# A change to a kernel

A Trainium2 kernel in raw Bass. Each change is traced through the code before it is run; then its result is given, and at the end why.

## The inputs

From the reference program:

~~~python
kernel_name = 'mk_lm_tower_d1_tok_ids256_r4_1c4cf9'
~~~

The reference program's inputs, by name, type and shape:

~~~text
x: int32 [8, 256]
L0_tok_byte_embed: float32 [64, 32]
L0_tok_channel_embed: float32 [4, 32]
L0_tok_start_token: float32 [32]
L0_tok_in_w: float32 [64, 32]
L0_tok_in_b: float32 [64]
L0_tok_conv_w: float32 [6, 64, 64, 3]
L0_tok_conv_b: float32 [6, 64]
L0_tok_pw_w: float32 [6, 64, 64]
L0_tok_pw_b: float32 [6, 64]
L0_tok_out1_w: float32 [64, 64]
L0_tok_out1_b: float32 [64]
L0_tok_out2_w: float32 [64, 64]
L0_tok_out2_b: float32 [64]
L0_attn_Q: float32 [8, 64, 64]
L0_attn_E: float32 [8, 64, 64]
L0_ffn_ln1_w: float32 [64]
L0_ffn_ln2_w: float32 [64]
L0_ffn_wq: float32 [64, 64]
L0_ffn_wk: float32 [32, 64]
L0_ffn_wv: float32 [32, 64]
L0_ffn_wo: float32 [64, 64]
L0_ffn_router_w: float32 [8, 64]
L0_ffn_w1: float32 [8, 170, 64]
L0_ffn_w2: float32 [8, 64, 170]
L0_ffn_w3: float32 [8, 170, 64]
~~~

## The kernel

This version passes the check below. Parts that the changes do not touch are left out, as marked.

~~~python
import concourse.bass as bass
from concourse import mybir
from contextlib import ExitStack
import numpy as np
B, T, C, V, EMB = 8, 256, 64, 64, 32
LAYERS, TAPS, PAD = 6, 3, 64
HEADS = 8
NH, NKV, HD = 4, 2, 16
NE, HID, MAIN = 8, 170, 128
REM = HID - MAIN
PAIRS, TILES, P = 4, 16, 128
CH = NE + NE // 2
NEG = -1e30
ATT_SCALE, FFN_SCALE, HH_SCALE = 64.0, 16.0, 4.0
def tower(nc, x, tcn_w, tcn_b, out2_b, emb, in_b, attn_q, attn_e, qkv_w, wo_t, ln1, ln2, router,
          w1m, w1r, w3m, w3r, w2m, w2r, cos_t, sin_t, out):
    f32, f16, bf16, i32 = mybir.dt.float32, mybir.dt.float16, mybir.dt.bfloat16, mybir.dt.int32
    ALU = mybir.AluOpType
    ACT = mybir.ActivationFunctionType
    AX = mybir.AxisListType.X
    NBLK = 3 * LAYERS + LAYERS + 2
    ctx = ExitStack()
    with ctx:
        def sb(name, shape, dt=f32):
            return ctx.enter_context(nc.sbuf_tensor(name, shape, dt))
        def sem(name):
            return ctx.enter_context(nc.semaphore(name))
        bank = [ctx.enter_context(nc.psum_tensor(f"bank{i}", [P, 512], f32)) for i in range(8)]
        NW, NX = NBLK * P, 4 * (PAD + T)
# ... lines 30 to 54 left out
        L = sb("L", [P, TILES, V])
# ... lines 56 to 60 left out
        s2 = sb("s2", [P, 2, 4, 2, V])
        shl = sb("shl", [P, 2, 4, 4, V], f16)
# ... lines 63 to 71 left out
        RING = 6
# ... lines 73 to 84 left out
        NWO = NH * C + NH
# ... lines 86 to 118 left out
        ge = sqr[:, 0, :, :].rearrange("p a (i j) -> p a i j", j=NE)
        gt = sqr[:, 1, :, :].rearrange("p a (i j) -> p a i j", j=NE)
        lowidx = sb("lowidx", [P, NE, NE])
        gate = sb("gate", [P, TILES, NE])
        sil = qT[:, :, 3, :]
        moe = qst[:, :, :, :, :, :].rearrange("p a b c d e -> p (a b c d e)")[:, 0:4 * 2 * NE * C].bitcast(f32) \
            .rearrange("p (a e c) -> p a e c", a=4, e=NE)
        fin = L
        names = ["ld_tok", "ld_emb", "ld_tcn0", "ld_tcn1", "ld_attn", "ld_ffn", "ld_w1", "ld_w3", "ld_w2", "stored",
                 "gchain", "consts", "memz", "bd_zero", "vchain", "embc_ready", "table_ps", "table_ready",
                 "onehot_ready", "emb_ps", "x_ready", "conv_ps", "hid_ready", "out_gelu", "pw_ps", "pw_gelu", "out1_ps",
                 "logits_ps", "logits_read", "lsub_ready", "exp_ready", "lsum_ready", "ln_ready", "var_ready", "rstd_ready",
                 "s_ready", "shl_ready", "h_ready", "tr32_ps", "tr16_ps", "sTs_ready", "twice_ready", "bdT_ready", "bdS_ready",
                 "M_ps", "M_ready", "q_ps", "q_ready", "om_ps", "om_ready", "o_ps", "o_ready", "o_high", "o_low", "e_ps", "h2_ready",
                 "var2_ready", "rstd2_ready", "q1_ready", "rinv_ready", "hr_ready", "hsplit_ready", "trh_ps", "hTs_ready",
                 "qkv_ps", "rope_ready", "parts2_ready", "v_ready", "split_ready", "stk_ps", "stk_ready", "p1_ps", "max_ready",
                 "nms_ready", "nmT_ps", "nmT_ready", "p2_ps", "exp2_ready", "y_ps", "y_ready", "yT_ps", "yT_ready",
                 "wo_ps", "x2_ready", "ym_ready", "ss_ready", "r2_ready", "fs_ready", "fsplit_ready", "trf_ps", "fTs_ready",
                 "rt_ps", "rexp_in", "rexp_ready", "gate_ready", "a_ps", "b_ps", "sil_ready", "hh_ready", "w2_ps",
                 "mix_ready", "fin_ready", "wts_ready", "w1cast", "w2_scaled", "w2_cast", "hx_ready", "hi_ready", "lo_ready", "wt_zero_low", "wt_zero_high"]
        S = {n: sem(n) for n in names}
        QKV_BANK = (5, 5, 2, 0)
        STACK_B = {(0, 0): 6, (0, 1): 7, (2, 1): 8, (2, 2): 9, (3, 0): 10, (3, 1): 11, (4, 1): 12, (4, 2): 13,
                   (5, 0): 14, (5, 1): 15}
        GATE_STEPS = ((6, 7, 8), (12, 13, 14), (36, 37, 38), (39, 46, 47))
        def stack_bank(g):
            return g % 2 if g < 6 else 1
        block = ctx.enter_context(nc.Block())
        def xrows(half):
            return x[4 * half:4 * half + 4, 0:T - 1]
# ... lines 149 to 202 left out
        def _(pool):
            n = [0]
            def link(ins):
                n[0] += 1
                ins.then_inc(S["gchain"], 1)
                pool.wait_ge(S["gchain"], n[0])
            made = [0]
            def const(ins):
                made[0] += 1
                ins.then_inc(S["consts"], 1)
                pool.wait_ge(S["consts"], made[0])
# ... lines 214 to 255 left out
            def split(dst, src, ready):
                link(nc.gpsimd.tensor_copy(dst[:, :, 0, :], src))
                nc.gpsimd.tensor_tensor(dst[:, :, 1, :], src, dst[:, :, 0, :], ALU.subtract).then_inc(S[ready], 1)
            def inverse_root(dst, src, p, before, ready):
                g4 = slice(4 * p, 4 * p + 4)
                pool.wait_ge(S[before], p + 1)
                nc.gpsimd.tensor_tensor(stat[:, dst, g4], stat[:, src, g4], neghalf[:, 0:4], ALU.pow) \
                    .then_inc(S[ready], 1)
            def variance_root(p):
                inverse_root(4, 3, p, "var_ready", "rstd_ready")
            def first_split(p):
                pool.wait_ge(S["s_ready"], p + 1)
                if p >= 2:
                    pool.wait_ge(S["M_ps"], p - 1)
                split(shl[:, p % 2, :, 1:3, :], s2[:, p % 2, :, 0, :], "shl_ready")
            def first_h(p):
                g4 = slice(4 * p, 4 * p + 4)
                pool.wait_ge(S["ln_ready"], 1)
                nc.gpsimd.tensor_tensor(h[:, g4, :], L[:, g4, :], stat[:, 1, g4].unsqueeze(2)
                                        .to_broadcast([P, 4, V]), ALU.subtract).then_inc(S["h_ready"], 1)
            def variance2_root(p):
                inverse_root(12, 11, p, "var2_ready", "rstd2_ready")
            def square2_root(p):
                inverse_root(6, 5, p, "q1_ready", "rinv_ready")
            def second_split(p):
                pool.wait_ge(S["hr_ready"], p + 1)
                if p:
                    pool.wait_ge(S["trh_ps"], p)
                split(shlB[:, :, :, :], hrB[:, :, :], "hsplit_ready")
            def third_root(p):
                inverse_root(8, 7, p, "ss_ready", "r2_ready")
            def third_split(p):
                pool.wait_ge(S["fs_ready"], p + 1)
                if p >= 2:
                    pool.wait_ge(S["trf_ps"], p - 1)
                split(shl[:, p % 2, :, 1:3, :], s2[:, p % 2, :, 0, :], "fsplit_ready")
            def head_sum(b):
                pool.wait_ge(S["ym_ready"], 2 * b + 2)
                m = ym[:, b % 2, :, :, :]
                link(nc.gpsimd.tensor_tensor(m[:, :, 0:2, :], m[:, :, 0:2, :], m[:, :, 2:4, :], ALU.add))
                link(nc.gpsimd.tensor_tensor(m[:, :, 0, :], m[:, :, 0, :], m[:, :, 1, :], ALU.add))
                nc.gpsimd.tensor_tensor(x2[:, 2 * b:2 * b + 2, :], m[:, :, 0, :], xf[:, 2 * b:2 * b + 2, :],
                                        ALU.add).then_inc(S["x2_ready"], 1)
                pool.wait_ge(S["x2_ready"], b + 1)
            def both_rows(p):
                g4 = slice(4 * p, 4 * p + 4)
                nc.gpsimd.tensor_tensor(hx[:, g4, :], h[:, g4, :], x2[:, g4, :], ALU.add).then_inc(S["hx_ready"], 1)
                pool.wait_ge(S["hx_ready"], p + 1)
            def low_part(u):
                v, i = u // 3, u % 3
                pool.wait_ge(S["hi_ready"], u + 1)
                if v >= 3:
                    pool.wait_ge(S["w2_ps"], 4 * (v - 2))
                nc.gpsimd.tensor_tensor(hhx[:, v % 3, 1, i, :], hh[:, u % RING, :], hhx[:, v % 3, 0, i, :],
                                        ALU.subtract).then_inc(S["lo_ready"], 1)
                pool.wait_ge(S["lo_ready"], u + 1)
            pool.wait_ge(S["w2_scaled"], 2)
            for i, (dst, src) in enumerate(((w2h, w2s), (w2xh, w2x))):
                link(nc.gpsimd.tensor_copy(dst[:, 0, :, :], src))
                nc.gpsimd.tensor_tensor(dst[:, 1, :, :], src, dst[:, 0, :, :], ALU.subtract).then_inc(S["w2_cast"], 1)
                pool.wait_ge(S["w2_cast"], i + 1)
            variance_root(0)
            first_split(0)
            variance_root(1)
            def pair_parts(p):
                pool.wait_ge(S["rope_ready"], 1)
                pool.wait_ge(S["stk_ps"], 4 * (p - 1))
                r6 = rope[:, :, :].rearrange("p a (n e) -> p a n e", e=HD)
                t6 = rot[:, :, :].rearrange("p a (n e) -> p a n e", e=HD)
                d_ = qst[:, p % 2, :, :, :, :]
                q_, k_ = slice(0, 4), slice(4, 6)
                link(nc.gpsimd.tensor_copy(d_[:, :, :, 0, :], r6))
                link(nc.gpsimd.tensor_tensor(t6, r6, d_[:, :, :, 0, :], ALU.subtract))
                link(nc.gpsimd.tensor_copy(d_[:, :, q_, 3, :], t6[:, :, q_, :]))
                link(nc.gpsimd.tensor_copy(d_[:, :, k_, 1, :], t6[:, :, k_, :]))
                link(nc.gpsimd.tensor_tensor(d_[:, :, q_, 5, :], t6[:, :, q_, :], d_[:, :, q_, 3, :], ALU.subtract))
                link(nc.gpsimd.tensor_tensor(d_[:, :, k_, 2, :], t6[:, :, k_, :], d_[:, :, k_, 1, :], ALU.subtract))
                for i, (heads, dst, src) in enumerate(((q_, 1, 0), (q_, 2, 0), (q_, 4, 3), (k_, 3, 0), (k_, 5, 0),
                                                       (k_, 4, 1))):
                    nc.gpsimd.tensor_copy(d_[:, :, heads, dst, :], d_[:, :, heads, src, :]) \
                        .then_inc(S["parts2_ready"], 1)
                    pool.wait_ge(S["parts2_ready"], i + 1)
            def low_rows(g):
                pool.wait_ge(S["o_high"], g + 1)
                nc.gpsimd.tensor_tensor(oTx[:, g % 2, 1, :, :], oT[:, g % 2, :, :], oTx[:, g % 2, 0, :, :],
                                        ALU.subtract).then_inc(S["o_low"], 1)
                pool.wait_ge(S["o_low"], g + 1)
            for g in range(TILES):
# ... lines 344 to 346 left out
                if s == 0 and p + 1 < PAIRS:
                    first_split(p + 1)
                if g == 4:
                    first_h(0)
# ... lines 351 to 383 left out
        def _(act):
            def conv_gelu(l, p):
                act.wait_ge(S["conv_ps"], PAIRS * l + p + 1)
                if l:
                    act.wait_ge(S["pw_ps"], PAIRS * (l - 1) + p + 1)
                nc.scalar.activation(hid1[:, p, :], bank[p][:, 0:T], ACT.Gelu,
                                     bias=bt[:, l:l + 1]).then_inc(S["hid_ready"], 1)
            def pw_gelu(l, p):
                act.wait_ge(S["pw_ps"], PAIRS * l + p + 1)
                if l:
                    act.wait_ge(S["x_ready"], PAIRS * l + p + 1)
                nc.scalar.activation(hid2[:, p, :], bank[4 + p][:, 0:T], ACT.Gelu,
                                     bias=bt[:, LAYERS + l:LAYERS + l + 1]).then_inc(S["pw_gelu"], 1)
            def out_gelu(p):
                act.wait_ge(S["out1_ps"], p + 1)
                nc.scalar.activation(hid1[:, p, :], bank[p][:, 0:T], ACT.Gelu,
                                     bias=bt[:, 2 * LAYERS:2 * LAYERS + 1]).then_inc(S["out_gelu"], 1)
            act.wait_ge(S["ld_tcn0"], 64)
            for l in range(LAYERS - 1):
# ... lines 403 to 419 left out
            def exponentials(p):
                act.wait_ge(S["lsub_ready"], p + 1)
                if p >= 2:
                    act.wait_ge(S["lsum_ready"], p - 1)
                nc.scalar.activation(ex[:, p % 2, :, :], L[:, 4 * p:4 * p + 4, :], ACT.Exp) \
                    .then_inc(S["exp_ready"], 1)
            def chunk_rows(p):
                act.wait_ge(S["s_ready"], p + 1)
                act.wait_ge(S["consts"], 9)
                for src in range(2):
                    for dst in range(2):
                        sq = slice(64 * src, 64 * src + 64)
                        dq = slice(64 * dst, 64 * dst + 64)
                        o = bdS[dq, 8 * p:8 * p + 8, dq].rearrange("p (a cc) i -> p a cc i", cc=2)[:, :, src, :]
                        r = nc.scalar.copy(o, s2[sq, p % 2, :, dst, :])
                r.then_inc(S["bdS_ready"], 1)
            def rows_twice(p):
                act.wait_ge(S["shl_ready"], p + 1)
                nc.scalar.copy(shl[:, p % 2, :, 0:4:3, :], shl[:, p % 2, :, 1:3, :]) \
                    .then_inc(S["twice_ready"], 1)
            def turned_rows(p):
                act.wait_ge(S["tr32_ps"], p + 1)
                for hf in range(2):
                    q = slice(64 * hf, 64 * hf + 64)
                    r = nc.scalar.copy(bdT[q, 8 * p:8 * p + 8, q], bank[0][q, :].rearrange("p (a u) -> p a u", u=64))
                r.then_inc(S["bdT_ready"], 1)
                act.wait_ge(S["tr16_ps"], p + 1)
                nc.scalar.copy(sTs[:, 4 * p:4 * p + 4, :].rearrange("p a b -> p (a b)"),
                               bank[1][:, 0:256].bitcast(f16)).then_inc(S["sTs_ready"], 1)
            def outer_out(p):
                act.wait_ge(S["M_ps"], p + 1)
                for hf in range(2):
                    q = slice(64 * hf, 64 * hf + 64)
                    r = nc.scalar.copy(bdM[q, 2 * p:2 * p + 2, :, q],
                                       bank[1][q, 0:384].rearrange("p (b k j) -> p b k j", b=2, k=3))
                r.then_inc(S["M_ready"], 1)
            def q_out(p, a):
                act.wait_ge(S["q_ps"], 4 * p + a + 1)
                if p >= 2:
                    act.wait_ge(S["o_ps"], 4 * (p - 1))
                nc.scalar.mul(qT[:, p % 2, a, :], bank[2 + a % 2][:, :], 1.0 / ATT_SCALE).then_inc(S["q_ready"], 1)
            def o_out(g):
                act.wait_ge(S["o_ps"], g + 1)
                if g >= 2:
                    act.wait_ge(S["o_low"], g - 1)
                nc.scalar.mul(oT[:, g % 2, :, :].rearrange("p a (cc t) -> p cc a t", cc=2),
                              bank[6][:, :].rearrange("p (cc a t) -> p cc a t", cc=2, a=4), 1.0 / ATT_SCALE) \
                    .then_inc(S["o_ready"], 1)
                act.wait_ge(S["o_ready"], g + 1)
                if g >= 2:
                    act.wait_ge(S["e_ps"], g - 1)
                nc.scalar.copy(oTx[:, g % 2, 0, :, :], oT[:, g % 2, :, :]).then_inc(S["o_high"], 1)
            def h_rows(p):
                act.wait_ge(S["trh_ps"], p + 1)
                nc.scalar.copy(hTs[:, 4 * p:4 * p + 4, :].rearrange("p a b -> p (a b)"),
                               bank[QKV_BANK[p]][:, 0:256].bitcast(f16)).then_inc(S["hTs_ready"], 1)
            def stacked(g):
                act.wait_ge(S["stk_ps"], g + 1)
                nc.scalar.copy(qkT[:, g, :, :].rearrange("p a b -> p (a b)"),
                               bank[stack_bank(g)][0:96, 0:384].bitcast(bf16)).then_inc(S["stk_ready"], 1)
            chunk_rows(0)
            turned_rows(0)
            rows_twice(0)
            outer_out(0)
            for a in range(4):
                q_out(0, a)
            exponentials(0)
            exponentials(1)
            for g in range(TILES):
                p, s = g // 4, g % 4
                if s == 3 and p + 1 < PAIRS:
                    q_out(p + 1, 3)
                o_out(g)
                if g == 2:
                    exponentials(2)
                    exponentials(3)
                if g == 3:
                    act.wait_ge(S["lsum_ready"], PAIRS)
                    nc.scalar.activation(stat[:, 1, :], stat[:, 0, :], ACT.Ln).then_inc(S["ln_ready"], 1)
                if s == 0 and p + 1 < PAIRS:
                    chunk_rows(p + 1)
                if s == 0 and p >= 2:
                    h_rows(p - 2)
                if s == 1 and p + 1 < PAIRS:
                    rows_twice(p + 1)
                    turned_rows(p + 1)
                if s == 2 and p + 1 < PAIRS:
                    outer_out(p + 1)
                    for a in range(3):
                        q_out(p + 1, a)
                if p == PAIRS - 1:
                    stacked(s)
            def probs(b, u):
                act.wait_ge(S["p2_ps"], 3 * b + u + 1)
                if b >= 2:
                    act.wait_ge(S["y_ps"], b - 1)
                nc.scalar.activation(pT[:, b % 2, u, :], bank[5 + (3 * b + u) % 2][:, :],
                                     ACT.Exp).then_inc(S["exp2_ready"], 1)
            def y_rows(b):
                act.wait_ge(S["y_ps"], b + 1)
                if b >= 2:
                    act.wait_ge(S["wo_ps"], 2 * b - 2)
                nc.scalar.copy(yT[:, b % 2, :], bank[7][:, 0:T]).then_inc(S["yT_ready"], 1)
            def f_rows(p, b_):
                act.wait_ge(S["trf_ps"], p + 1)
                nc.scalar.copy(fTs[:, 4 * p:4 * p + 4, :].rearrange("p a b -> p (a b)"),
                               bank[b_][:, 0:256].bitcast(f16)).then_inc(S["fTs_ready"], 1)
            def router_exp(p):
                act.wait_ge(S["rexp_in"], p + 1)
                nc.scalar.activation(lg[:, p, :, :], lg[:, p, :, :], ACT.Exp).then_inc(S["rexp_ready"], 1)
# ... lines 530 to 550 left out
            def high_part(u):
                v, i = u // 3, u % 3
                act.wait_ge(S["hh_ready"], u + 1)
                if v >= 3:
                    act.wait_ge(S["w2_ps"], 4 * (v - 2))
                nc.scalar.copy(hhx[:, v % 3, 0, i, :], hh[:, u % RING, :]).then_inc(S["hi_ready"], 1)
# ... lines 557 to 576 left out
        def _(dve):
            n = [0]
            def link(ins):
                n[0] += 1
                ins.then_inc(S["vchain"], 1)
                dve.wait_ge(S["vchain"], n[0])
            V_ = nc.vector
# ... lines 584 to 604 left out
            for p in range(PAIRS):
                dve.wait_ge(S["emb_ps"], p + 1)
                V_.tensor_copy(Xp[:, p, PAD + 1:PAD + T], bank[p][:, 1:T]).then_inc(S["x_ready"], 1)
            def residual(l, p):
                dve.wait_ge(S["pw_gelu"], PAIRS * l + p + 1)
                dve.wait_ge(S["conv_ps"], PAIRS * l + p + 1)
                V_.tensor_tensor(Xp[:, p, PAD:PAD + T], Xp[:, p, PAD:PAD + T], hid2[:, p, :], ALU.add) \
                    .then_inc(S["x_ready"], 1)
            def split16(hi, lo, src, scale, scratch):
                link(V_.tensor_scalar(scratch, src, scale, None, ALU.mult))
                link(V_.tensor_copy(hi, scratch))
                link(V_.tensor_tensor(lo, scratch, hi, ALU.subtract))
            def weights_setup(stage):
# ... lines 618 to 631 left out
                elif stage in (2, 3):
                    dve.wait_ge(S["ld_w1" if stage == 2 else "ld_w3"], 64)
                    dst = w1h if stage == 2 else w3h
                    link(V_.tensor_scalar(w1s[:, :, :], w1s[:, :, :], lns[:, 1:2], FFN_SCALE, ALU.mult, ALU.mult))
# ... lines 636 to 647 left out
            def bc4(ap):
                return ap.unsqueeze(2).to_broadcast([P, 4, V])
            def logits_out(p):
                g4 = slice(4 * p, 4 * p + 4)
                dve.wait_ge(S["logits_ps"], p + 1)
                (V_.tensor_tensor(L[:, g4, :].rearrange("p (hf tt) v -> p tt hf v", hf=2),
                                      bank[4 + p][:, 0:256].rearrange("p (tt hf v) -> p tt hf v", tt=2, hf=2),
                                      b2bc[:, :].unsqueeze(1).unsqueeze(1).to_broadcast([P, 2, 2, V]), ALU.add)
                 .then_inc(S["logits_read"], 1))
            def ln0_a(p):
                g4 = slice(4 * p, 4 * p + 4)
                dve.wait_ge(S["logits_read"], p + 1)
                link(V_.tensor_reduce(stat[:, 2, g4], L[:, g4, :], AX, ALU.max))
                V_.tensor_tensor(L[:, g4, :], L[:, g4, :], bc4(stat[:, 2, g4]), ALU.subtract) \
                    .then_inc(S["lsub_ready"], 1)
                dve.wait_ge(S["lsub_ready"], p + 1)
            def centre(p, src, c_, q_, at, ready):
                g4 = slice(4 * p, 4 * p + 4)
                link(V_.tensor_reduce(stat[:, 2, g4], src, AX, ALU.add))
                link(V_.scalar_tensor_tensor(c_, bc4(stat[:, 2, g4]), -1.0 / V, src, ALU.mult, ALU.add))
                link(V_.tensor_tensor(q_, c_, c_, ALU.mult))
                link(V_.tensor_reduce(stat[:, 9, g4], q_, AX, ALU.add))
                V_.tensor_scalar(stat[:, at, g4], stat[:, 9, g4], 1.0 / V, 1e-5, ALU.mult, ALU.add) \
                    .then_inc(S[ready], 1)
            def ln0_b(p):
                centre(p, L[:, 4 * p:4 * p + 4, :], cen[:, p % 2], sqr[:, p % 2], 3, "var_ready")
            def exp_sum(p):
                dve.wait_ge(S["exp_ready"], p + 1)
                V_.tensor_reduce(stat[:, 0, 4 * p:4 * p + 4], ex[:, p % 2, :, :], AX, ALU.add) \
                    .then_inc(S["lsum_ready"], 1)
            def ln0_c(p):
                g4 = slice(4 * p, 4 * p + 4)
                dve.wait_ge(S["rstd_ready"], p + 1)
                if p >= 2:
                    dve.wait_ge(S["shl_ready"], p - 1)
                    dve.wait_ge(S["M_ps"], p - 1)
                    dve.wait_ge(S["bdS_ready"], p - 1)
                V_.tensor_tensor(s2[:, p % 2, :, :, :], cen[:, p % 2, :, :].unsqueeze(2).to_broadcast([P, 4, 2, V]),
                                 stat[:, 4, g4].unsqueeze(2).unsqueeze(2).to_broadcast([P, 4, 2, V]), ALU.mult) \
                    .then_inc(S["s_ready"], 1)
            def mask_omega(g):
                dve.wait_ge(S["om_ps"], g + 1)
                if g >= 2:
                    dve.wait_ge(S["o_ps"], g - 1)
                V_.tensor_tensor(om[:, g % 2, :].rearrange("p (a t) -> p a t", t=64),
                                 bank[4][:, :].rearrange("p (a t) -> p a t", t=64),
                                 trimul[:, :].unsqueeze(1).to_broadcast([P, 8, 64]), ALU.mult) \
                    .then_inc(S["om_ready"], 1)
            def ln2_a(p):
                g4 = slice(4 * p, 4 * p + 4)
                dve.wait_ge(S["e_ps"], 4 * p + 4)
                dve.wait_ge(S["h_ready"], p + 1)
                V_.tensor_tensor(h[:, g4, :], h[:, g4, :], bank[7][:, 0:256].rearrange("p (a c) -> p a c", a=4),
                                 ALU.add).then_inc(S["h2_ready"], 1)
                dve.wait_ge(S["h2_ready"], p + 1)
            def ln2_b(p):
                if p:
                    dve.wait_ge(S["hr_ready"], p)
                centre(p, h[:, 4 * p:4 * p + 4, :], cenB[:, :, :], sqrB[:, :, :], 11, "var2_ready")
            def ln2_c(p):
                g4 = slice(4 * p, 4 * p + 4)
                dve.wait_ge(S["rstd2_ready"], p + 1)
                link(V_.tensor_tensor(xf[:, g4, :], cenB[:, :, :], bc4(stat[:, 12, g4]), ALU.mult))
                link(V_.tensor_tensor(stat[:, 10, g4], stat[:, 12, g4], stat[:, 12, g4], ALU.mult))
                link(V_.tensor_tensor(stat[:, 10, g4], stat[:, 10, g4], stat[:, 9, g4], ALU.mult))
                V_.tensor_scalar(stat[:, 5, g4], stat[:, 10, g4], 1.0 / V, 1e-6, ALU.mult, ALU.add) \
                    .then_inc(S["q1_ready"], 1)
            def ln2_d(p):
                g4 = slice(4 * p, 4 * p + 4)
                dve.wait_ge(S["rinv_ready"], p + 1)
                if p:
                    dve.wait_ge(S["hsplit_ready"], p)
                V_.tensor_tensor(hrB[:, :, :], xf[:, g4, :], bc4(stat[:, 6, g4]), ALU.mult) \
                    .then_inc(S["hr_ready"], 1)
# ... lines 722 to 729 left out
                    def half(ap, k):
                        return ap.rearrange("p a (n two e) -> p a n two e", two=2, e=8)[:, :, :, k, :]
# ... lines 732 to 741 left out
            def exact_parts(p):
                if p >= 2:
                    dve.wait_ge(S["stk_ps"], 4 * (p - 1))
                r6 = rope[:, :, :].rearrange("p a (n e) -> p a n e", e=HD)
                t6 = rot[:, :, :].rearrange("p a (n e) -> p a n e", e=HD)
                d_ = qst[:, p % 2, :, :, :, :]
                link(V_.tensor_copy(d_[:, :, :, 0, :], r6))
                link(V_.tensor_tensor(t6, r6, d_[:, :, :, 0, :], ALU.subtract))
                link(V_.tensor_copy(d_[:, :, 0:4, 3, :], t6[:, :, 0:4, :]))
                link(V_.tensor_copy(d_[:, :, 4:6, 1, :], t6[:, :, 4:6, :]))
            def exact_parts_end(p):
                t6 = rot[:, :, :].rearrange("p a (n e) -> p a n e", e=HD)
                d_ = qst[:, p % 2, :, :, :, :]
                V_.tensor_tensor(d_[:, :, 0:4, 5, :], t6[:, :, 0:4, :], d_[:, :, 0:4, 3, :], ALU.subtract)
                V_.tensor_tensor(d_[:, :, 4:6, 2, :], t6[:, :, 4:6, :], d_[:, :, 4:6, 1, :], ALU.subtract)
                V_.tensor_copy(d_[:, :, 0:4, 1, :], d_[:, :, 0:4, 0, :])
                V_.tensor_copy(d_[:, :, 0:4, 2, :], d_[:, :, 0:4, 0, :])
                V_.tensor_copy(d_[:, :, 0:4, 4, :], d_[:, :, 0:4, 3, :])
                V_.tensor_copy(d_[:, :, 4:6, 3, :], d_[:, :, 4:6, 0, :])
                V_.tensor_copy(d_[:, :, 4:6, 5, :], d_[:, :, 4:6, 0, :])
                n_split = min(p, 2) + 1
                V_.tensor_copy(d_[:, :, 4:6, 4, :], d_[:, :, 4:6, 1, :]).then_inc(S["split_ready"], 1)
                dve.wait_ge(S["split_ready"], n_split)
            dve.wait_ge(S["ld_tcn1"], 48)
            residual(LAYERS - 1, 0)
            residual(LAYERS - 1, 1)
            residual(LAYERS - 1, 2)
            logits_out(0)
            ln0_a(0)
            residual(LAYERS - 1, 3)
            ln0_b(0)
            logits_out(1)
            ln0_c(0)
            logits_out(2)
            logits_out(3)
            ln0_a(1)
            ln0_b(1)
            ln0_a(2)
            ln0_a(3)
            dve.wait_ge(S["consts"], 6)
            for g in range(TILES):
                p, s = g // 4, g % 4
                mask_omega(g)
                if g == 0:
                    exp_sum(0)
                    exp_sum(1)
# ... lines 788 to 808 left out
            def row_max(b):
                for u in range(3):
                    dve.wait_ge(S["p1_ps"], 3 * b + u + 1)
                    g, h0, nh = (2 * b, 0, 4) if u == 0 else (2 * b + 1, 2 * (u - 1), 2)
                    V_.tensor_reduce(nmx[:, g, h0:h0 + nh],
                                     bank[3 + (3 * b + u) % 2][:, :].rearrange("p (n s) -> p n s", n=nh),
                                     AX, ALU.max, negate=True).then_inc(S["max_ready"], 1)
                dve.wait_ge(S["max_ready"], 3 * b + 3)
                src, d_, r_ = nmx[:, 2 * b:2 * b + 2, :], nms[:, b % 2, :, :, :], nmr[:, b % 2, :, :]
# ... lines 818 to 821 left out
                link(V_.tensor_copy(d_[:, :, :, 1], r_))
                V_.tensor_tensor(d_[:, :, :, 2], r_, d_[:, :, :, 1], ALU.subtract).then_inc(S["nms_ready"], 1)
            def max_out(b):
                dve.wait_ge(S["nmT_ps"], b + 1)
                if b >= 2:
                    dve.wait_ge(S["p2_ps"], 3 * b - 3)
                V_.tensor_copy(nmT[:, b % 2, :, :].rearrange("p a b -> p (a b)"),
                               bank[0][0:3 * NH, 0:P].bitcast(bf16)).then_inc(S["nmT_ready"], 1)
            def share(g):
                b = g // 2
                dve.wait_ge(S["wo_ps"], g + 1)
                if b >= 2:
                    dve.wait_ge(S["x2_ready"], b - 1)
                link(V_.reciprocal(rec[:, g, :], bank[2][:, NH * C:NWO]))
                V_.tensor_tensor(ym[:, b % 2, g % 2, :, :], bank[2][:, 0:NH * C].rearrange("p (n c) -> p n c", n=NH),
                                 rec[:, g, :].unsqueeze(2).to_broadcast([P, NH, C]), ALU.mult) \
                    .then_inc(S["ym_ready"], 1)
            def rms_square(p):
                g4 = slice(4 * p, 4 * p + 4)
                dve.wait_ge(S["x2_ready"], 2 * p + 2)
                link(V_.tensor_tensor(sqr[:, p % 2, :, :], x2[:, g4, :], x2[:, g4, :], ALU.mult))
                link(V_.tensor_reduce(stat[:, 10, g4], sqr[:, p % 2, :, :], AX, ALU.add))
                V_.tensor_scalar(stat[:, 7, g4], stat[:, 10, g4], 1.0 / C, 1e-6, ALU.mult, ALU.add) \
                    .then_inc(S["ss_ready"], 1)
            def rms_rows(p):
                g4 = slice(4 * p, 4 * p + 4)
                dve.wait_ge(S["r2_ready"], p + 1)
                if p >= 2:
                    dve.wait_ge(S["fsplit_ready"], p - 1)
                V_.tensor_tensor(s2[:, p % 2, :, 0, :], x2[:, g4, :], bc4(stat[:, 8, g4]), ALU.mult) \
                    .then_inc(S["fs_ready"], 1)
            def b8(ap):
                return ap.unsqueeze(2).to_broadcast([P, 4, NE])
            def router_in(p):
                g4 = slice(4 * p, 4 * p + 4)
                dve.wait_ge(S["rt_ps"], p + 1)
                l_ = lg[:, p, :, :]
                ps = bank[(1, 1, 7, 4)[p]][:, 0:4 * NE].rearrange("p (a e) -> p a e", a=4)
                link(V_.tensor_reduce(stat[:, 10, g4], ps, AX, ALU.max))
                link(V_.tensor_tensor(l_, ps, b8(stat[:, 10, g4]), ALU.subtract))
                V_.tensor_scalar(l_, l_, 1.0 / FFN_SCALE, None, ALU.mult).then_inc(S["rexp_in"], 1)
            def ranks(p):
                dve.wait_ge(S["rexp_ready"], p + 1)
                l_ = lg[:, p, :, :]
                e_i = l_.unsqueeze(3).to_broadcast([P, 4, NE, NE])
                e_j = l_.unsqueeze(2).to_broadcast([P, 4, NE, NE])
                low = lowidx[:, :, :].unsqueeze(1).to_broadcast([P, 4, NE, NE])
                link(V_.tensor_tensor(gt[:, :, :, :], e_j, e_i, ALU.is_gt))
                link(V_.tensor_tensor(ge[:, :, :, :], e_j, e_i, ALU.is_ge))
                link(V_.tensor_tensor(ge[:, :, :, :], ge[:, :, :, :], low, ALU.mult))
            def ranks_end(p):
                g4 = slice(4 * p, 4 * p + 4)
                link(V_.tensor_tensor(ge[:, :, :, :], ge[:, :, :, :], gt[:, :, :, :], ALU.max))
                link(V_.tensor_reduce(gate[:, g4, :], ge[:, :, :, :], AX, ALU.add))
            def gates(p):
                g4 = slice(4 * p, 4 * p + 4)
                l_ = lg[:, p, :, :]
                link(V_.scalar_tensor_tensor(gate[:, g4, :], gate[:, g4, :], 1.5, l_, ALU.is_lt, ALU.mult))
                link(V_.tensor_reduce(stat[:, 10, g4], l_, AX, ALU.add))
                link(V_.tensor_reduce(stat[:, 9, g4], gate[:, g4, :], AX, ALU.add))
                link(V_.scalar_tensor_tensor(stat[:, 9, g4], stat[:, 10, g4], 1e-9, stat[:, 9, g4], ALU.mult, ALU.add))
                link(V_.reciprocal(stat[:, 10, g4], stat[:, 9, g4]))
                V_.scalar_tensor_tensor(gate[:, g4, :], gate[:, g4, :], 1.0 / (HH_SCALE * FFN_SCALE),
                                        b8(stat[:, 10, g4]), ALU.mult, ALU.mult) \
                    .then_inc(S["gate_ready"], 1)
                dve.wait_ge(S["gate_ready"], p + 1)
# ... lines 888 to 919 left out
            def mix(g):
                dve.wait_ge(S["w2_ps"], 16 * (g // 4) + 12 + g % 4 + 1)
                V_.tensor_tensor(moe[:, g % 4, :, :], bank[4 + g % 4][:, :].rearrange("p (e c) -> p e c", e=NE),
                                 gate[:, g, :].unsqueeze(2).to_broadcast([P, NE, C]), ALU.mult) \
                    .then_inc(S["mix_ready"], 1)
            def reduce_rows(g):
                dve.wait_ge(S["mix_ready"], g + 1)
                dve.wait_ge(S["hx_ready"], PAIRS)
                link(V_.tensor_reduce(fin[:, g, :], moe[:, g % 4, :, :].rearrange("p e c -> p c e"), AX, ALU.add))
                V_.tensor_tensor(fin[:, g, :], fin[:, g, :], hx[:, g, :], ALU.add).then_inc(S["fin_ready"], 1)
# ... lines 930 to 962 left out
        def _(pe):
            def mm(out_, l_, r_, a, z, skip=False):
                return nc.tensor.matmul(out_, l_, r_, start=a, stop=z, skip_group_check=skip)
# ... lines 966 to 973 left out
            def conv(l, p):
                pe.wait_ge(S["x_ready"], PAIRS * l + p + 1)
                if l:
                    pe.wait_ge(S["hid_ready"], PAIRS * (l - 1) + p + 1)
                for k in range(TAPS):
                    at = PAD - (TAPS - 1 - k) * 2 ** l
                    r = mm(bank[p][:, 0:T], Wt[:, (TAPS + 1) * l + k, :], Xp[:, p, at:at + T], k == 0, k == TAPS - 1)
                r.then_inc(S["conv_ps"], 1)
            def pointwise(l, p):
                pe.wait_ge(S["hid_ready"], PAIRS * l + p + 1)
                if l:
                    pe.wait_ge(S["pw_gelu"], PAIRS * (l - 1) + p + 1)
                mm(bank[4 + p][:, 0:T], Wt[:, (TAPS + 1) * l + TAPS, :], hid1[:, p, :], True, True) \
                    .then_inc(S["pw_ps"], 1)
            def out1(p):
                pe.wait_ge(S["x_ready"], PAIRS * LAYERS + p + 1)
                mm(bank[p][:, 0:T], Wt[:, NBLK - 2, :], Xp[:, p, PAD:PAD + T], True, True) \
                    .then_inc(S["out1_ps"], 1)
            def logits(p):
                pe.wait_ge(S["out_gelu"], p + 1)
                for tt in range(2):
                    r = mm(bank[4 + p][:, P * tt:P * tt + P], hid1[:, p, P * tt:P * tt + P], Wt[:, NBLK - 1, :],
                           True, True)
                r.then_inc(S["logits_ps"], 1)
            for l in range(LAYERS - 1):
# ... lines 999 to 1006 left out
                for p in range(PAIRS):
                    pointwise(l, p)
            l = LAYERS - 1
            conv(l, 0)
            conv(l, 1)
# ... lines 1012 to 1025 left out
            def prep(p):
                pe.wait_ge(S["s_ready"], p + 1)
                pe.wait_ge(S["consts"], 3)
                if p == 0:
                    pe.wait_ge(S["out_gelu"], 2)
                else:
                    pe.wait_ge(S["bdT_ready"], p)
                    pe.wait_ge(S["M_ready"], p)
                for a in range(4):
                    r = nc.tensor.transpose(bank[0][:, P * a:P * a + P],
                                            s2[:, p % 2, a, :, :].rearrange("p a b -> p (a b)"), identf[:, :])
                r.then_inc(S["tr32_ps"], 1)
                pe.wait_ge(S["shl_ready"], p + 1)
                for a in range(4):
                    r = nc.tensor.transpose(bank[1][:, 64 * a:64 * a + 64].bitcast(f16),
                                            shl[:, p % 2, a, 1:3, :].rearrange("p a b -> p (a b)"), ident16[:, :])
                r.then_inc(S["tr16_ps"], 1)
            def outer_sums(p):
                pe.wait_ge(S["sTs_ready"], p + 1)
                pe.wait_ge(S["twice_ready"], p + 1)
                for hf in range(2):
                    for k in range(3):
                        o = bank[1][:, 64 * (3 * hf + k):64 * (3 * hf + k) + 64]
                        parts = [(2 * hf, 64 if k == 0 else P)] + ([(2 * hf + 1, 64)] if k == 2 else [])
                        prods = [(a, rows, x_, w_) for a, rows in parts for x_, w_ in ((0, 0), (0, 1), (1, 0))]
                        for i, (a, rows, x_, w_) in enumerate(prods):
                            r = mm(o, shl[0:rows, p % 2, a, 2 * x_:2 * x_ + 2, :].rearrange("p a b -> p (a b)"),
                                   shl[0:rows, p % 2, a, 1 + w_, :], i == 0, i == len(prods) - 1)
                r.then_inc(S["M_ps"], 1)
            def query(p, a):
                if p == 0 and a == 0:
                    pe.wait_ge(S["wts_ready"], 1)
                    pe.wait_ge(S["out_gelu"], PAIRS)
                if 4 * p + a >= 2:
                    pe.wait_ge(S["q_ready"], 4 * p + a - 1)
                rhs = sTs[:, 4 * p:4 * p + 4, :].rearrange("p a b -> p (a b)")
                for w in range(2):
                    r = mm(bank[2 + a % 2][:, :], qwh[:, w, a, :], rhs, w == 0, w == 1)
                r.then_inc(S["q_ps"], 1)
            def omega(g):
                p = g // 4
                pe.wait_ge(S["q_ready"], 4 * p + 4)
                pe.wait_ge(S["bdT_ready"], p + 1)
                if g == 0:
                    pe.wait_ge(S["logits_read"], 1)
                if g >= 1:
                    pe.wait_ge(S["om_ready"], g)
                for cc in range(2):
                    t0 = P * (g % 4) + 64 * cc
                    r = mm(bank[4][:, 256 * cc:256 * cc + 256].rearrange("p (a t) -> p a t", a=4),
                           bdT[:, 2 * g + cc, :], qT[:, p % 2, :, t0:t0 + 64], True, True)
                r.then_inc(S["om_ps"], 1)
            def attend(g):
                p = g // 4
                pe.wait_ge(S["om_ready"], g + 1)
                pe.wait_ge(S["bdS_ready"], p + 1)
                pe.wait_ge(S["M_ready"], p + 1)
                if g == 0:
                    pe.wait_ge(S["logits_read"], 3)
                if g >= 1:
                    pe.wait_ge(S["o_ready"], g)
                for cc in range(2):
                    k = 2 * (g % 2) + cc
                    o = bank[6][:, 256 * cc:256 * cc + 256]
                    t0 = P * (g % 4) + 64 * cc
                    r = mm(o, bdS[:, 2 * g + cc, :], om[:, g % 2, 256 * cc:256 * cc + 256], True, k == 0)
                    if k:
                        r = mm(o.rearrange("p (a t) -> p a t", a=4), bdM[:, g // 2, k - 1, :],
                               qT[:, p % 2, :, t0:t0 + 64], False, True)
                r.then_inc(S["o_ps"], 1)
            def project(g):
                pe.wait_ge(S["o_low"], g + 1)
                if g == 0:
                    pe.wait_ge(S["logits_read"], 4)
                if g % 4 == 0 and g:
                    pe.wait_ge(S["h2_ready"], g // 4)
                for a in range(4):
                    for n, (x_, w_) in enumerate(((0, 0), (0, 1), (1, 0))):
                        r = mm(bank[7][:, 64 * (g % 4):64 * (g % 4) + 64], oTx[:, g % 2, x_, a, :], ewx[:, w_, a, :],
                               a == 0 and n == 0, a == 3 and n == 2)
                r.then_inc(S["e_ps"], 1)
            def rows(p):
                pe.wait_ge(S["hsplit_ready"], p + 1)
                before = (("logits_read", 2), ("v_ready", 1), ("q_ready", TILES), ("nmT_ready", 4))[p]
                pe.wait_ge(S[before[0]], before[1])
                b_ = bank[QKV_BANK[p]]
                for a in range(4):
                    r = nc.tensor.transpose(b_[:, 64 * a:64 * a + 64].bitcast(f16),
                                            shlB[:, a, :, :].rearrange("p a b -> p (a b)"), ident16[:, :])
                r.then_inc(S["trh_ps"], 1)
            def qkv(p):
                pe.wait_ge(S["hTs_ready"], p + 1)
                if p == 0:
                    pe.wait_ge(S["w1cast"], 1)
                for a in range(4):
                    for w in range(2):
                        r = mm(bank[QKV_BANK[p]][:, P * a:P * a + P], hTs[:, 4 * p + a, :], qkvh[:, w, :], w == 0, w == 1)
                r.then_inc(S["qkv_ps"], 1)
            def stack(g):
# ... lines 1125 to 1129 left out
                if g < 2:
                    pe.wait_ge(S[("bdT_ready", "M_ready")[g]], PAIRS)
                else:
                    pe.wait_ge(S["stk_ready"], g - 1 if g < 6 else g)
                for n_ in range(6):
                    r = nc.tensor.transpose(bank[stack_bank(g)][0:96, 64 * n_:64 * n_ + 64].bitcast(bf16),
# ... lines 1136 to 1138 left out
            def scores_for_max(b, u):
                pe.wait_ge(S["stk_ready"], 2 * b + (1 if u == 0 else 2))
                U = 3 * b + u
                if U == 0:
# ... lines 1143 to 1161 left out
            def max_rows(b):
                pe.wait_ge(S["nms_ready"], b + 1)
                if b:
                    pe.wait_ge(S["nmT_ready"], b)
                if b == 0:
                    pe.wait_ge(S["stk_ready"], 5)
                if b == 4:
                    pe.wait_ge(S["v_ready"], PAIRS)
                for a in range(2):
                    r = nc.tensor.transpose(bank[0][0:3 * NH, 64 * a:64 * a + 64].bitcast(bf16),
                                            nms[:, b % 2, a, :, :].rearrange("p a b -> p (a b)"), identb[:, :])
                r.then_inc(S["nmT_ps"], 1)
            def scores_shifted(b, u):
                pe.wait_ge(S["nmT_ready"], b + 1)
                U = 3 * b + u
# ... lines 1177 to 1212 left out
            def out_rows(b, a):
                pe.wait_ge(S["yT_ready"], b + 1)
                g = 2 * b + a
                if g:
                    pe.wait_ge(S["ym_ready"], g)
                else:
                    pe.wait_ge(S["v_ready"], 3)
                    pe.wait_ge(S["ld_ffn"], 16 * 16)
                mm(bank[2][:, 0:NWO], yT[:, b % 2, P * a:P * a + P], wo_sb[:, :], True, True) \
                    .then_inc(S["wo_ps"], 1)
            def f_transposed(p, b_):
# ... lines 1224 to 1228 left out
                elif p == 2:
                    pe.wait_ge(S["exp2_ready"], 3 * B)
                else:
                    pe.wait_ge(S["mix_ready"], 1)
                for a in range(4):
                    r = nc.tensor.transpose(bank[b_][:, 64 * a:64 * a + 64].bitcast(f16),
                                            shl[:, p % 2, a, 1:3, :].rearrange("p a b -> p (a b)"), ident16[:, :])
                r.then_inc(S["trf_ps"], 1)
            def routed(p, b_):
                pe.wait_ge(S["fTs_ready"], p + 1)
                if p == 2:
                    pe.wait_ge(S["yT_ready"], B)
                if p == 3:
                    pe.wait_ge(S["mix_ready"], 5)
                for a in range(4):
                    for w in range(2):
                        r = mm(bank[b_][:, NE * a:NE * a + NE], fTs[:, 4 * p + a, :], rwh[:, w, :], w == 0, w == 1)
                r.then_inc(S["rt_ps"], 1)
            prep(0)
            outer_sums(0)
            for a in range(4):
                query(0, a)
            omega(0)
            pe.wait_ge(S["ld_attn"], 48)
            for g in range(TILES):
                p, s = g // 4, g % 4
                if s == 0 and p >= 2:
                    rows(p - 2)
                if s == 3 and p + 1 < PAIRS:
                    query(p + 1, 3)
                    attend(g)
                    omega(g + 1)
                else:
                    if g + 1 < TILES:
                        omega(g + 1)
                    attend(g)
                if s == 2 and p + 1 < PAIRS:
                    outer_sums(p + 1)
                    query(p + 1, 0)
                if g:
                    project(g - 1)
                if s == 1 and p + 1 < PAIRS:
                    prep(p + 1)
                if s == 2 and p + 1 < PAIRS:
                    query(p + 1, 1)
                    query(p + 1, 2)
                if s == 1 and p >= 2:
                    qkv(p - 2)
                if p == PAIRS - 1:
                    stack(s)
            scores_for_max(0, 0)
# ... lines 1280 to 1286 left out
            def stack_at(b, place):
                if (b, place) in STACK_B:
                    stack(STACK_B[b, place])
# ... lines 1290 to 1322 left out
            def down(n_, k, t_):
# ... lines 1324 to 1327 left out
                if v == 0 and t_ >= 2:
                    pe.wait_ge(S["fTs_ready"] if t_ == 2 else S["rexp_in"], 3)
                if n_ and k == 0:
                    pe.wait_ge(S["mix_ready"], 4 * (n_ - 1) + t_ + 1)
                if t_ == 0 and n_ in (1, 2) and k == 0:
                    pe.wait_ge(S["fTs_ready"] if n_ == 1 else S["rexp_in"], PAIRS)
                o = bank[4 + t_]
                c = slice(P * t_, P * t_ + P)
# ... lines 1336 to 1344 left out
            for n_ in range(PAIRS):
                rhs = fTs[:, 4 * n_:4 * n_ + 4, :].rearrange("p a b -> p (a b)")
                pe.wait_ge(S["fTs_ready"], n_ + 1)
                for k in range(NE // 2):
                    for i in range(3):
# ... lines 1350 to 1352 left out
                        for w_, b0, read, done in ((w1h, 0, "sil_ready", "a_ps"), (w3h, 2, "hh_ready", "b_ps")):
                            if u == 0:
                                pe.wait_ge(S["nmT_ready" if b0 == 0 else "ym_ready"], B if b0 == 0 else TILES)
                                pe.wait_ge(S["w1cast"], 2)
                            if u == 1:
                                pe.wait_ge(S["rexp_in" if b0 == 0 else "max_ready"], 2 if b0 == 0 else 3 * B)
                            if u >= 2:
                                pe.wait_ge(S[read], u - 1)
# ... lines 1361 to 1377 left out
def kernel(**inputs):
# ... lines 1379 to 1384 left out
    def cat(*xs):
        return _np.concatenate(xs, axis=1)
# ... lines 1387 to 1397 left out
    cos_t = (_np.tile(_np.cos(ang), (1, NH + NKV)) * scale).astype(_np.float32)
    sin_t = (_np.tile(_np.sin(ang) * sign, (1, NH + NKV)) * scale).astype(_np.float32)
# ... lines 1400 to 1414 left out
    for name, v in arrs.items():
        v = _np.ascontiguousarray(v)
        arrays[f"in_{name}_dram"] = v
        args.append(nc.dram_tensor(f"in_{name}_dram", v.shape, _mybir.dt.from_np(v.dtype), kind="ExternalInput").ap())
    args.append(nc.dram_tensor("out_0_dram", (B, T, C), _mybir.dt.float32, kind="ExternalOutput").ap())
# ... lines 1420 to 1423 left out
~~~

## The check

Each version is built for the chip and then run in the instruction-level simulator with its race detector on. The run must end, and the outputs must be finite and agree with the reference within bounds. A version can fail by a data race, a semaphore race, a deadlock, NaN or inf, wrong values, a read of memory that it has not written, or a refusal by the build. The simulator fills memory that was never written with NaN and refuses most reads of bytes that still belong to an earlier tile.

## Change 1, to the kernel above

~~~diff
--- before.py
+++ after.py
@@ -128,7 +128,7 @@
                  "gchain", "consts", "memz", "bd_zero", "vchain", "embc_ready", "table_ps", "table_ready",
                  "onehot_ready", "emb_ps", "x_ready", "conv_ps", "hid_ready", "out_gelu", "pw_ps", "pw_gelu", "out1_ps",
                  "logits_ps", "logits_read", "lsub_ready", "exp_ready", "lsum_ready", "ln_ready", "var_ready", "rstd_ready",
-                 "s_ready", "shl_ready", "h_ready", "tr32_ps", "tr16_ps", "sTs_ready", "twice_ready", "bdT_ready", "bdS_ready",
+                 "s_ready", "shl0_ready", "shl_ready", "h_ready", "tr32_ps", "tr16_ps", "sTs_ready", "twice_ready", "bdT_ready", "bdS_ready",
                  "M_ps", "M_ready", "q_ps", "q_ready", "om_ps", "om_ready", "o_ps", "o_ready", "o_high", "o_low", "e_ps", "h2_ready",
                  "var2_ready", "rstd2_ready", "q1_ready", "rinv_ready", "hr_ready", "hsplit_ready", "trh_ps", "hTs_ready",
                  "qkv_ps", "rope_ready", "parts2_ready", "v_ready", "split_ready", "stk_ps", "stk_ready", "p1_ps", "max_ready",
@@ -315,7 +315,6 @@
                 nc.gpsimd.tensor_tensor(dst[:, 1, :, :], src, dst[:, 0, :, :], ALU.subtract).then_inc(S["w2_cast"], 1)
                 pool.wait_ge(S["w2_cast"], i + 1)
             variance_root(0)
-            first_split(0)
             variance_root(1)
             def pair_parts(p):
                 pool.wait_ge(S["rope_ready"], 1)
@@ -434,7 +433,7 @@
                         r = nc.scalar.copy(o, s2[sq, p % 2, :, dst, :])
                 r.then_inc(S["bdS_ready"], 1)
             def rows_twice(p):
-                act.wait_ge(S["shl_ready"], p + 1)
+                act.wait_ge(S["shl_ready" if p else "shl0_ready"], max(p, 1))
                 nc.scalar.copy(shl[:, p % 2, :, 0:4:3, :], shl[:, p % 2, :, 1:3, :]) \
                     .then_inc(S["twice_ready"], 1)
             def turned_rows(p):
@@ -480,9 +479,11 @@
             chunk_rows(0)
             turned_rows(0)
             rows_twice(0)
+            q_out(0, 0)
+            q_out(0, 1)
             outer_out(0)
-            for a in range(4):
-                q_out(0, a)
+            q_out(0, 2)
+            q_out(0, 3)
             exponentials(0)
             exponentials(1)
             for g in range(TILES):
@@ -504,8 +505,9 @@
                     rows_twice(p + 1)
                     turned_rows(p + 1)
                 if s == 2 and p + 1 < PAIRS:
+                    q_out(p + 1, 0)
                     outer_out(p + 1)
-                    for a in range(3):
+                    for a in range(1, 3):
                         q_out(p + 1, a)
                 if p == PAIRS - 1:
                     stacked(s)
@@ -679,7 +681,7 @@
                 g4 = slice(4 * p, 4 * p + 4)
                 dve.wait_ge(S["rstd_ready"], p + 1)
                 if p >= 2:
-                    dve.wait_ge(S["shl_ready"], p - 1)
+                    dve.wait_ge(S["shl_ready"], max(p - 2, 1))
                     dve.wait_ge(S["M_ps"], p - 1)
                     dve.wait_ge(S["bdS_ready"], p - 1)
                 V_.tensor_tensor(s2[:, p % 2, :, :, :], cen[:, p % 2, :, :].unsqueeze(2).to_broadcast([P, 4, 2, V]),
@@ -767,11 +769,15 @@
             residual(LAYERS - 1, 1)
             residual(LAYERS - 1, 2)
             logits_out(0)
+            ln0_b(0)
+            residual(LAYERS - 1, 3)
             ln0_a(0)
-            residual(LAYERS - 1, 3)
-            ln0_b(0)
             logits_out(1)
             ln0_c(0)
+            dve.wait_ge(S["s_ready"], 1)
+            link(V_.tensor_copy(shl[:, 0, :, 1, :], s2[:, 0, :, 0, :]))
+            V_.tensor_tensor(shl[:, 0, :, 2, :], s2[:, 0, :, 0, :], shl[:, 0, :, 1, :], ALU.subtract) \
+                .then_inc(S["shl0_ready"], 1)
             logits_out(2)
             logits_out(3)
             ln0_a(1)
@@ -1035,7 +1041,7 @@
                     r = nc.tensor.transpose(bank[0][:, P * a:P * a + P],
                                             s2[:, p % 2, a, :, :].rearrange("p a b -> p (a b)"), identf[:, :])
                 r.then_inc(S["tr32_ps"], 1)
-                pe.wait_ge(S["shl_ready"], p + 1)
+                pe.wait_ge(S["shl_ready" if p else "shl0_ready"], max(p, 1))
                 for a in range(4):
                     r = nc.tensor.transpose(bank[1][:, 64 * a:64 * a + 64].bitcast(f16),
                                             shl[:, p % 2, a, 1:3, :].rearrange("p a b -> p (a b)"), ident16[:, :])
@@ -1245,9 +1251,11 @@
                         r = mm(bank[b_][:, NE * a:NE * a + NE], fTs[:, 4 * p + a, :], rwh[:, w, :], w == 0, w == 1)
                 r.then_inc(S["rt_ps"], 1)
             prep(0)
+            query(0, 0)
+            query(0, 1)
             outer_sums(0)
-            for a in range(4):
-                query(0, a)
+            query(0, 2)
+            query(0, 3)
             omega(0)
             pe.wait_ge(S["ld_attn"], 48)
             for g in range(TILES):
@@ -1263,8 +1271,8 @@
                         omega(g + 1)
                     attend(g)
                 if s == 2 and p + 1 < PAIRS:
+                    query(p + 1, 0)
                     outer_sums(p + 1)
-                    query(p + 1, 0)
                 if g:
                     project(g - 1)
                 if s == 1 and p + 1 < PAIRS:
~~~

### Trace

1. The hunks in the diff's order.
   - `names`: adds the semaphore `shl0_ready`.
   - Pool: removes `first_split(0)`, which wrote `shl[:,0,:,1:3,:]` and made the first increment of `shl_ready`.
   - ACT `rows_twice`: waits on `shl0_ready` ≥ 1 for p = 0, else on `shl_ready` ≥ p.
   - ACT prologue: `q_out(0,0)` and `q_out(0,1)` go before `outer_out(0)`.
   - ACT loop at s = 2: `q_out(p+1,0)` goes before `outer_out(p+1)`.
   - DVE `ln0_c`: the threshold on `shl_ready` becomes `max(p-2, 1)`.
   - DVE prologue: `ln0_b(0)` and `residual(5,3)` go before `ln0_a(0)`, and a DVE split of `s2[:,0]` into `shl[:,0]` is added after `ln0_c(0)`.
   - PE `prep`: waits on `shl0_ready` for p = 0, else on `shl_ready` ≥ p.
   - PE prologue: `query(0,0)` and `query(0,1)` (banks 2 and 3, reading `sTs`) go before `outer_sums(0)`.
   - PE loop at s = 2: `query(p+1,0)` goes before `outer_sums(p+1)`.

2. The counts of `shl_ready`. Pool now runs `first_split(1)`, `(2)` and `(3)` from the loop, giving the values 1, 2 and 3. `rows_twice(1)` waits for 1, `rows_twice(3)` for 3, and `prep(p)` waits for p. These counts match the printed producers. For p = 0 the single increment of `shl0_ready` meets both waits of 1.

3. `ln0_c(2)` waits for `max(0,1)` = 1 and `ln0_c(3)` for 1. Can `s2[:,0]` be overwritten while its split still reads it? At p = 2 the wait `dve.wait_ge(S["M_ps"], p - 1)` needs 1. `outer_sums(0)` makes that increment after `twice_ready` ≥ 1, and `rows_twice(0)` ran after `shl0_ready` ≥ 1, which is the completion of the DVE split. At p = 3, `shl_ready` ≥ 1 is exactly the end of `first_split(1)`. The reuse of `s2` is ordered.

4. The new DVE split. `dve.wait_ge(S["s_ready"], 1)` follows `ln0_c(0)`, so `s2[:,0]` has landed. The copy into slot 1 is passed through `link`, which waits for its completion before the subtract reads slot 1. The operands are SBUF tensors of `[P,4,64]`, fp32 in and fp16 out, and DVE may take them. `rows_twice(0)` and the second half of `prep(0)` both wait on `shl0_ready`. The later Pool write to `shl[:,0]` by `first_split(2)` waits on `M_ps` ≥ 1. No hole here.

5. The DVE prologue after the change is
   `logits_out(0)`, `ln0_b(0)`, `residual(LAYERS - 1, 3)`, `ln0_a(0)`.
   `logits_out(0)` writes `L[:, 0:4, :]` and ends with `.then_inc(S["logits_read"], 1)`, with no wait after it. Before the change the next reader of `L` was `ln0_a(0)`, whose first line after the slice is `dve.wait_ge(S["logits_read"], p + 1)`. Does `ln0_b(0)` have such a wait?

6. `ln0_b(0)` calls `centre(0, L[:, 0:4, :], cen[:, 0], sqr[:, 0], 3, "var_ready")`. The first line of `centre` after the slice is `link(V_.tensor_reduce(stat[:, 2, g4], src, AX, ALU.add))`. `link` waits only after issuing the reduce. Between the write of `L[:,0:4,:]` and this read there is no wait at all. The Trainium skill's VectorE page states that the DRAIN does not make a same-engine read-after-write safe, and that without a semaphore the tail of a tile just written can be read stale. This is therefore an unordered read after write over `L[:,0:4,:]`, on every schedule. The surrounding code guards each such dependency: `ln0_a` waits for `lsub_ready`, and `ln2_a` waits for `h2_ready` before `ln2_b`.

7. Does the swap also change the values? Centring removes the row mean, so subtracting the row maximum beforehand is immaterial apart from rounding. `ln0_a(0)` then overwrites `stat[:,2,0:4]` and `L[:,0:4,:]` after `centre`'s linked reads of them, and it waits for `logits_read` ≥ 1. `cen` is already written and linked. The reordered arithmetic is sound; only the missing wait is a fault.

8. PE prologue: `prep(0)`, `query(0,0)`, `query(0,1)`, `outer_sums(0)`. `query` reads `rhs = sTs[:, 4 * p:4 * p + 4, :]`. Its waits for (0,0) are `wts_ready` ≥ 1 and `out_gelu` ≥ 4; `if 4 * p + a >= 2` is false. For (0,1) there are none. `sTs[:,0:4,:]` is written by ACT in `turned_rows(0)`, which increments `sTs_ready`. Who waits for that on PE before the query? The wait stands in `outer_sums`: `pe.wait_ge(S["sTs_ready"], p + 1)`, which now comes after the two queries.

9. Can another wait cover it? `prep(0)` waits for `s_ready`, `consts`, `out_gelu` ≥ 2 and `shl0_ready`, all before its own transposes. `turned_rows(0)` waits for `tr16_ps` ≥ 1, the end of those very transposes, so the write of `sTs` starts after the last of `prep(0)`. `out_gelu` ≥ 4 concerns the TCN activations that write `hid1`, not `sTs`. `wts_ready` is incremented in lines left out, and its name and the use with `qwh` tie it to weights; no printed line ties it to `sTs`. So `query(0,0)` reads `sTs` unordered with ACT's write, possibly before it was ever written.

10. The loop case, g = 2, p = 0: `omega(3)`, `attend(2)`, `query(1,0)`, `outer_sums(1)`. `query(1,0)` waits for `q_ready` ≥ 3. `attend(2)` waits for `o_ready` ≥ 2, which `o_out(1)` raises on ACT before `rows_twice(1)` and `turned_rows(1)` at g = 1. `omega(3)` asks for `q_ready` ≥ 4, `bdT_ready` ≥ 1 and `om_ready` ≥ 3. None implies `sTs_ready` ≥ 2. The same race recurs at g = 6 and g = 10.

11. Is there a cycle among the reordered waits? ACT in `q_out(0,0)` waits for `q_ps` ≥ 1, and PE reaches `query(0,0)` before `outer_sums(0)`, so both sides have the same order. The `wts_ready` wait was already needed before `omega(0)`. DVE's next block on PE is `mask_omega(0)`, after the prologue. `ln0_b(0)` needs only `L`, and Pool's `variance_root(0)` follows `var_ready`. Banks 2 and 3 are free by `out_gelu` ≥ 4, and bank 1 is untouched by the queries. No deadlock shows in the printed lines.

12. Weighing. The fault met first is the DVE read of `L[:,0:4,:]` directly behind its unwaited write. The `sTs` read on PE follows, across engines, and could also be seen as a read of unwritten bytes, but it comes later and is itself unordered. Both are accesses that nothing orders, so a data race is the forecast.

Verdict before the run: it fails with a data race (chance of passing: 3 in 100).

### Result

The version failed with a data race.

~~~text
RaceCondition: Single-core race (core 0)
READ(L) without proper synchronization with prior op WRITE(L) which is DVE instruction #65, but this READ is only synchronized with DVE instructions through #63.
Prior Instruction I-1549 : DVE TensorTensor wait:S[logits_ps]>=1 out=[dt.float32@L_set:[[1024, 128], [64, 2], [128, 2], [1, 64]]] in=[dt.float32@bank4_set:[[512, 128], [1, 256]], dt.float32@b2bc_set:[[64, 128], [0, 2], [0, 2], [1, 64]]] op=AluOpType.add  update:S[logits_read]++1
Current Instruction I-1550 : DVE TensorReduce out=[dt.float32@stat_set+32:[[256, 128], [1, 4]]] in=[dt.float32@L_set:[[1024, 128], [64, 4], [1, 64]]] op=AluOpType.add axis=AxisListType.X  update:S[vchain]++1
~~~

## Trying a fix

Steps 5 and 6 found this fault: I-1549 is `logits_out(0)`, DVE #65, and I-1550 is `centre`'s first reduce, synchronized only through #63. `ln0_b` must wait for `logits_read`. Steps 8 to 10 name the same slip in `query`, which needs `sTs_ready`.

~~~diff
--- before.py
+++ after.py
@@ -673,4 +673,5 @@
                     .then_inc(S[ready], 1)
             def ln0_b(p):
+                dve.wait_ge(S["logits_read"], p + 1)
                 centre(p, L[:, 4 * p:4 * p + 4, :], cen[:, p % 2], sqr[:, p % 2], 3, "var_ready")
             def exp_sum(p):
@@ -1060,4 +1061,5 @@
                 r.then_inc(S["M_ps"], 1)
             def query(p, a):
+                pe.wait_ge(S["sTs_ready"], p + 1)
                 if p == 0 and a == 0:
                     pe.wait_ge(S["wts_ready"], 1)
~~~

`logits_read` ≥ 1 is the completion of the write of `L[:, 0:4, :]`, and `sTs_ready` ≥ p + 1 is the end of `turned_rows(p)`. That copy needs only `prep(p)`, which PE issues before `query(p, 0)`, and ACT runs it before `q_out(p, 0)`, so neither wait closes a cycle. The main remaining risk is an alias of `cen`, `sqr` or `shl` in a left-out line that the moved DVE work now meets. A pass is likely. Chance of passing: 84 in 100.

The patched version passed the check.

The patched version passed, so the simulator's detector accepts both waits; it was not run on a chip. The patch cures the fault and keeps every reordering. In `ln0_b(1)` the wait repeats `ln0_a(1)`'s, and in `query` it is needed only at the first query of each `p`. No run tested the `sTs_ready` hunk alone. The forecast's "needs only `prep(p)`" holds for `turned_rows`' own waits; on ACT it also queues behind `chunk_rows(0)` or `rows_twice(p)`.

## Why change 1 failed

The rule that decides the case is on the Trainium skill's VectorE page: the DRAIN does not make a same-engine read-after-write safe, and the tail of a tile just written can be read stale. Before the change `ln0_a(0)` stood between the write and `centre`, and its wait on `logits_read` ordered every later DVE read of `L[:, 0:4, :]`. A chip could be harmed too: the page measured such stale reads on trn2; this kernel was not run there.

The trace in hindsight. The forecast was right. Steps 5 and 6 decided it: they name the missing wait on `logits_read` and the pair that the message prints. Steps 8 to 10 name a second race, on `sTs`; the patched version closes it with the wait in `query`, though no run shows it failing.

Step 9 is loose where it says of `prep(0)` "all before its own transposes": the `shl0_ready` wait stands between the fp32 and the fp16 transposes. Its conclusion holds, since `turned_rows(0)` writes `sTs` after `tr16_ps` ≥ 1. Step 11 is wrong that DVE's next block on PE is `mask_omega(0)`: after `ln0_b(0)`, `residual(LAYERS - 1, 3)` waits on `conv_ps` and `logits_out(1)` to `logits_out(3)` wait on `logits_ps`. Step 4 is loose on dtypes: the subtract also reads the fp16 slot 1 of `shl`. Steps 9 and 11 touch `wts_ready`, whose increment is left out. The pass of the patched version bears out, for the simulator, the conclusions of steps 3 and 4 and step 11's finding of no deadlock.

To carry over. When calls are reordered on one DVE queue, check which call held the wait on the producer's semaphore and whether the call now standing first waits before its read. When a PE reader moves ahead of another PE call, list the waits in that call that it used to inherit.
